# A change to a kernel

A Trainium2 kernel in Tile. Each change is traced through the code before it is run; then its result is given, and at the end why.

## The inputs

From the reference program:

~~~python
kernel_name = 'mk_adj_resnorm_d2_adj_512_ad221b'
def setup_inputs(seed: int = 0):
    np.random.seed(seed)
    _w = jnp.asarray
    def _rec_inputs():
        import jax
        import jax.numpy as jnp
        _gk = jax.random.key(seed)
        x = -0.0003929 + 0.9999 * jax.random.normal(jax.random.fold_in(_gk, 1), (64, 256, 512), jnp.float32)
        _w = (1.0 + jnp.arange(256, dtype=jnp.float32)) ** -0.5
        _w = _w / _w.mean()
        _pij = jnp.clip(0.125 * _w[:, None] * _w[None, :], 0.0, 1.0)
        _a = jax.random.uniform(jax.random.fold_in(_gk, 2), (64, 256, 256)) < _pij
        _a = jnp.logical_or(_a, jnp.swapaxes(_a, -1, -2))
        _a = jnp.logical_or(_a, jnp.eye(256, dtype=bool))
        _af = _a.astype(jnp.float32)
        _af = _af * jax.random.uniform(jax.random.fold_in(_gk, 3), (64, 256, 256), jnp.float32, 0.05, 1)
        adj = _af
        _nm = jnp.ones((64, 256), dtype=bool)
        nodemask = jnp.where(_nm, 1.0, 0.0).astype(jnp.float32)
        return x, adj, nodemask
    x, adj, nodemask = _rec_inputs()
    def _L0_gnn_setup():
        import jax, jax.numpy as jnp
        import numpy as np
        B, N, F_IN, F_HID, F_OUT = (32, 1024, 512, 512, 512)
        def _gcn_layer(x, adj, W, b):
            support = jnp.einsum('bnf,fh->bnh', x, W)
            return jnp.einsum('bnm,bmh->bnh', adj, support) + b
        key = jax.random.key(seed)
        ks = jax.random.split(key, 8)
        def xavier(k, fan_in, fan_out):
            bound = float(np.sqrt(6.0 / (fan_in + fan_out)))
            return jax.random.uniform(k, (fan_in, fan_out), jnp.float32, -bound, bound)
        return {'batch_graph': jax.random.normal(ks[0], (B, N, F_IN), jnp.float32), 'adj': jax.random.uniform(ks[1], (B, N, N), jnp.float32), 'W1': xavier(ks[2], F_IN, F_HID), 'b1': jnp.zeros((F_HID,), jnp.float32), 'W2': xavier(ks[3], F_HID, F_HID), 'b2': jnp.zeros((F_HID,), jnp.float32), 'W3': xavier(ks[4], F_HID, F_OUT), 'b3': jnp.zeros((F_OUT,), jnp.float32)}
    _L0_gnn_all = _L0_gnn_setup()
    _L0_gnn_in = {k: v for k, v in _L0_gnn_all.items() if k in ('W1', 'b1', 'W2', 'b2', 'W3', 'b3', )}
    del _L0_gnn_all
    def _L1_gnn_setup():
        import jax, jax.numpy as jnp
        import numpy as np
        B, N, IN_DIM, ATT_DIM = (2, 8192, 512, 512)
        key = jax.random.key(seed)
        k1, k2, k3, k4 = jax.random.split(key, 4)
        X = jax.random.normal(k1, (B, N, IN_DIM), dtype=jnp.float32)
        adj = jax.random.uniform(k2, (B, N, N), dtype=jnp.float32)
        mask = jnp.ones((B, N), dtype=jnp.float32)
        Wqk = jax.random.normal(k3, (IN_DIM, 2 * ATT_DIM), dtype=jnp.float32) / np.sqrt(IN_DIM)
        Wv = jax.random.normal(k4, (IN_DIM, IN_DIM), dtype=jnp.float32) / np.sqrt(IN_DIM)
        return {'X': X, 'adj': adj, 'mask': mask, 'Wqk': Wqk, 'Wv': Wv}
    _L1_gnn_all = _L1_gnn_setup()
    _L1_gnn_in = {k: v for k, v in _L1_gnn_all.items() if k in ('Wqk', 'Wv', )}
    del _L1_gnn_all
    return {
        "x": x,
        "adj": adj,
        "nodemask": nodemask,
        "L0_gnn_W1": _L0_gnn_in["W1"],
        "L0_gnn_b1": _L0_gnn_in["b1"],
        "L0_gnn_W2": _L0_gnn_in["W2"],
        "L0_gnn_b2": _L0_gnn_in["b2"],
        "L0_gnn_W3": _L0_gnn_in["W3"],
        "L0_gnn_b3": _L0_gnn_in["b3"],
        "L1_gnn_Wqk": _L1_gnn_in["Wqk"],
        "L1_gnn_Wv": _L1_gnn_in["Wv"],
    }
~~~

## The kernel

This version passes the check below.

~~~python
import math
from contextlib import ExitStack
import concourse.bass as bass
import concourse.tile as tile
from concourse import mybir
from concourse.masks import make_identity
from concourse._compat import with_exitstack
FP = mybir.dt.float32
AF = mybir.ActivationFunctionType
OP = mybir.AluOpType
AX = mybir.AxisListType
P = 128
PAIR = 2
G = PAIR
@with_exitstack
def gcn_then_graph_attention(ctx: ExitStack, tc: tile.TileContext, xT, xN, adjT, mask, W1, b1, W2, b2, W3, b3,
                             WqT, WkT, Wv, out):
    nc = tc.nc
    NPAIR = xT.shape[0]
    N, D = 256, 512
    NH, DC = N // P, D // P
    HD = D // 2
    EPS = 1e-5
    ISCALE = 1.0 / math.sqrt(D)
    KEYS = ("T1", "T2", "T3", "T4")
    const = ctx.enter_context(tc.tile_pool(name="const", bufs=1))
    pool = ctx.enter_context(tc.tile_pool(name="work", bufs=1))
    small = ctx.enter_context(tc.tile_pool(name="small", bufs=2))
    dram = ctx.enter_context(tc.tile_pool(name="dram", bufs=2, space=bass.MemoryType.DRAM))
    psum = ctx.enter_context(tc.tile_pool(name="psum", bufs=8, space=bass.MemoryType.PSUM))
    E = mybir.EngineType
    ctx.enter_context(tc.manual_schedule(engines={E.PE, E.DVE, E.Activation, E.Pool, E.SP}))
    def bank(shape=(P, G, N)):
        return psum.tile(list(shape), FP, name="ps", tag="ps")
    def tmp():
        return pool.tile([P, D], FP, name="tmp", bufs=6)
    def add(o, a, b):
        nc.vector.tensor_tensor(o, a, b, op=OP.add)
    def padd(o, a, b, op=OP.add):
        nc.gpsimd.tensor_tensor(o, a, b, op=op)
    def load_xT(i, between=None):
        t = pool.tile([P, DC, G, N], FP, name="xT", bufs=1)
        src = xT[i].rearrange("p (c g n) -> p c g n", c=DC, g=G)
        if between is None:
            nc.sync.dma_start(t, src)
        else:
            nc.sync.dma_start(t[:, 2:], src[:, 2:])
            between()
            nc.sync.dma_start(t[:, :2], src[:, :2])
        return [t[:, :2], t[:, 2:]]
    def load_adj(i):
        t = pool.tile([P, NH, G, N], FP, name="aT", bufs=2)
        nc.sync.dma_start(t, adjT[i].rearrange("p (k g n) -> p k g n", k=NH, g=G))
        return t
    def load_x(i):
        t = pool.tile([P, G, NH, D], FP, name="x", tag="x", bufs=1)
        nc.sync.dma_start(t, xN[i].rearrange("p (g h f) -> p g h f", g=G, h=NH))
        return t
    def b_steps(B, Ts, eng):
        sub = OP.subtract
        for o, a, b in ((2, B[3], B[1]), (0, B[1], B[0]), (1, B[3], Ts[0]), (3, B[2], Ts[1])):
            eng.tensor_tensor(Ts[o], a, b, op=sub)
            yield
    def b_sums(B, Ts, eng):
        for _ in b_steps(B, Ts, eng):
            pass
    def shaped(shape):
        t = tmp()
        if len(shape) == 2:
            return t
        return t[:, :shape[1] * shape[2]].rearrange("p (a b) -> p a b", a=shape[1])
    def seven(mm, shape, c11, c12, c21, c22, plus=None):
        x = bank(shape)
        mm(1, x, True)
        t1 = shaped(shape)
        nc.scalar.copy(t1, x)
        if plus is not None:
            padd(t1, t1, plus[0])
        yield
        v = bank(shape)
        mm(7, v, True)
        yield
        mm(6, x, False)
        u = shaped(shape)
        nc.scalar.copy(u, x)
        yield
        y = bank(shape)
        mm(2, y, True)
        c11(y, t1)
        yield
        mm(5, x, False)
        q = shaped(shape)
        nc.scalar.copy(q, x)
        if plus is not None:
            padd(q, q, plus[2])
        else:
            c22(v, q)
        yield
        mm(3, x, False)
        if plus is not None:
            c22(v, q)
            padd(u, u, plus[1])
        c12(x)
        yield
        mm(4, v, False)
        c21(v, u)
        yield
    def load_w(w, n):
        q = [tmp().rearrange("p (c f) -> p c f", c=2) if b == 1 else
             const.tile([P, 2, HD], FP, name=f"w{n}_{b}") for b in range(4)]
        ts = [const.tile([P, 2, HD], FP, name=f"w{n}_{s}") for s in KEYS]
        def load(b):
            k, j = 1 - b // 2, b % 2
            nc.sync.dma_start(q[b], w[k * HD:(k + 1) * HD, j * HD:(j + 1) * HD].rearrange("(c p) f -> p c f", p=P))
        def begin():
            for b in (0, 3, 1):
                load(b)
        def end():
            load(2)
            yield from b_steps(q, ts, nc.vector)
            wl[n] = {1: q[0], 2: q[2], 3: q[3], 4: ts[3], 5: ts[0], 6: ts[1], 7: ts[2]}
        return begin, end
    ident = const.tile([P, P], FP, name="ident")
    make_identity(nc, ident)
    def warm(n):
        ps = bank((P, P))
        for _ in range(n):
            nc.tensor.matmul(ps, lhsT=ident, rhs=ident, start=True, stop=True)
    warm(10)
    wl = {}
    begin, end = load_w(W1, 1)
    xTs = load_xT(0, begin)
    for _ in end():
        pass
    aTs = {0: load_adj(0)}
    bcol = []
    for n, b in ((1, b1), (2, b2)):
        t = const.tile([P, DC], FP, name=f"b{n}")
        nc.sync.dma_start(t, b)
        bcol.append(t)
    b3b = const.tile([P, D], FP, name="b3b")
    mask_t = const.tile([P, NH, NPAIR * G], FP, name="mask_t")
    mask_s = const.tile([P, NH, NPAIR * G], FP, name="mask_s")
    eps = const.tile([P, 1], FP, name="eps")
    nc.vector.memset(eps, EPS)
    def prepare():
        for n, w in ((2, W2), (3, W3)):
            begin, end = load_w(w, n)
            begin()
            yield from end()
        aTs[1] = load_adj(1)
        nc.sync.dma_start(b3b, b3.partition_broadcast(P))
        nc.sync.dma_start(mask_t, mask.rearrange("p (h b) -> p h b", h=NH))
        yield
        nc.vector.tensor_scalar(mask_s, mask_t, ISCALE, None, op0=OP.mult)
        yield from make_m()
    OUTER = ((1, 2), (6, 5), (7, 4), (3,))
    INNER = (1, 7, 6, 2, 5, 3, 4)
    STEPS = "ab" * 7 + "cd" * 7
    place = {n: k for k, n in enumerate(n for q in OUTER for n in q)}
    w_dram = [dram.tile([P, 7, len(q), HD], FP, name=f"mv_{k}", bufs=1) for k, q in enumerate(OUTER)]
    uses = []
    for k in STEPS:
        q = "abcd".index(k)
        uses.append((q, sum(u[0] == q for u in uses)))
    RING = 7
    ring = {}
    def fetch(k):
        if k < NPAIR * len(uses):
            q, n = uses[k % len(uses)]
            t = pool.tile([P, 2, HD], FP, name="ring", bufs=RING)
            nc.sync.dma_start(t[:, :len(OUTER[q])], w_dram[q][:, n])
            ring[k] = t
    def make_m():
        wq = pool.tile([P, DC, D], FP, name="wqT", tag="r", bufs=1)
        wk = pool.tile([P, DC, D], FP, name="wkT", tag="T", bufs=1)
        for d in range(DC):
            for t, w in ((wq, WqT), (wk, WkT)):
                nc.sync.dma_start(t[:, d], w[d * P:(d + 1) * P, :])
        m = pool.tile([P, 2, 2, D], FP, name="m", tag="v", bufs=1)
        v = pool.tile([P, 2, 2, D], FP, name="wv", tag="gt", bufs=1)
        nc.sync.dma_start(v, Wv.rearrange("(k c p) f -> p k c f", k=2, p=P))
        yield
        for f in range(DC):
            pt = bank((P, D))
            for d in range(DC):
                for j in range(DC):
                    nc.tensor.matmul(pt[:, j * P:(j + 1) * P], lhsT=wq[:, d, f * P:(f + 1) * P],
                                     rhs=wk[:, d, j * P:(j + 1) * P], start=(d == 0 and j == 0),
                                     stop=(d == DC - 1), skip_group_check=True)
            nc.scalar.copy(m[:, f // 2, f % 2, :], pt)
            yield
        t12 = pool.tile([P, 2, 2, D], FP, name="t12", tag="r", bufs=1)
        t34 = pool.tile([P, 2, 2, D], FP, name="t34", tag="T", bufs=1)
        sub = OP.subtract
        for o, a, b, op in ((t12[:, 0], v[:, 0], m[:, 0], sub), (t12[:, 1], m[:, 1], t12[:, 0], OP.add),
                            (t34[:, 0], m[:, 1], m[:, 0], sub), (t34[:, 1], v[:, 1], t12[:, 1], sub)):
            for c in range(2):
                nc.vector.tensor_tensor(o[:, c], a[:, c], b[:, c], op=op)
                yield
        B = {1: v[:, 0], 2: v[:, 1], 3: m[:, 1], 4: t34[:, 1], 5: t12[:, 0], 6: t12[:, 1], 7: t34[:, 0]}
        at = {n: k for k, n in enumerate(INNER)}
        for q, outer in enumerate(OUTER):
            for k, n in enumerate(outer):
                w = pool.tile([P, 7, HD], FP, name="w7", tag=("Za", "Ia")[place[n] % 2], bufs=1)
                blk = [B[n][:, c, j * HD:(j + 1) * HD] for c in range(2) for j in range(2)]
                for i, b in ((1, blk[0]), (2, blk[2]), (3, blk[3])):
                    nc.scalar.copy(w[:, at[i]], b)
                yield from b_steps(blk, [w[:, at[i]] for i in (5, 6, 7, 4)], nc.vector)
                nc.sync.dma_start(w_dram[q][:, :, k], w)
                yield
        for k in range(RING):
            fetch(k)
    def a_sums(blk, eng=nc.gpsimd):
        S = [pool.tile([P, 2, G, P], FP, name="S", tag="S", bufs=8) for _ in range(4)]
        sub = OP.subtract
        def first():
            eng.tensor_tensor(S[2], blk(0, 0), blk(1, 0), op=sub)
        def rest():
            eng.tensor_tensor(S[0], blk(1, 0), blk(1, 1), op=OP.add)
            eng.tensor_tensor(S[1], S[0], blk(0, 0), op=sub)
        def last():
            eng.tensor_tensor(S[3], blk(0, 1), S[1], op=sub)
        return {1: blk(0, 0), 2: blk(0, 1), 4: blk(1, 1), 5: S[0], 6: S[1], 7: S[2], 3: S[3]}, first, rest, last
    def lower_first(hT):
        return lambda h, k: hT[1 - k][:, :, :, h * P:(h + 1) * P]
    def support(src, w, last=None):
        C = [[pool.tile([P, G, HD], FP, name="sup", tag="sup", bufs=7) for _ in range(2)] for _ in range(2)]
        def mm(n, ps, first):
            for g in range(G):
                for c in range(2):
                    nc.tensor.matmul(ps[:, g], lhsT=src[n][:, c, g], rhs=w[n][:, c],
                                     start=(first and g == 0 and c == 0), stop=(g == G - 1 and c == 1),
                                     skip_group_check=True)
        steps = seven(mm, (P, G, HD), lambda y, t: add(C[0][0], y, t), lambda x: nc.scalar.copy(C[0][1], x),
                      lambda v, t: add(C[1][0], v, t), lambda v, t: add(C[1][1], v, t))
        for _ in range(2):
            next(steps)
            yield
        if last is not None:
            last()
        yield from steps
        return C
    def aggregate(C, aT, b):
        hT = [pool.tile([P, 2, G, N], FP, name="hT", tag="act", bufs=2) for _ in range(2)]
        src, first, rest, last = a_sums(lower_first(hT))
        for c in (2, 3, 0, 1):
            ps = bank()
            for g in range(G):
                for k in range(NH):
                    nc.tensor.matmul(ps[:, g], lhsT=C[k][c // 2][:, g, (c % 2) * P:(c % 2 + 1) * P],
                                     rhs=aT[:, k, g], start=(g == 0 and k == 0), stop=(g == G - 1 and k == NH - 1),
                                     skip_group_check=True)
            nc.scalar.activation(hT[c // 2][:, c % 2], ps, AF.Relu, bias=b[:, c:c + 1])
            if c == 3:
                first()
            if c == 1:
                rest()
            yield
        return src, last
    def adj_sums(aT, put):
        S = pool.tile([P, 4, G, P], FP, name="aS", bufs=1)
        blk = lambda i, k: aT[:, k, :, i * P:(i + 1) * P]
        sub = OP.subtract
        padd(S[:, 0], blk(1, 0), blk(1, 1))
        yield
        padd(S[:, 1], S[:, 0], blk(0, 0), sub)
        yield
        padd(S[:, 2], blk(0, 0), blk(1, 0), sub)
        yield
        padd(S[:, 3], blk(0, 1), S[:, 1], sub)
        put["aS"] = {1: blk(0, 0), 2: blk(0, 1), 4: blk(1, 1), 5: S[:, 0], 6: S[:, 1], 7: S[:, 2], 3: S[:, 3]}
    def t_sums(B):
        T = pool.tile([P, 4, G, HD], FP, name="T", tag="T", bufs=1)
        Ts = [T[:, k] for k in range(4)]
        b_sums((B[0][0], B[0][1], B[1][0], B[1][1]), Ts, nc.gpsimd)
        return Ts
    def adj_times(aS, B, Ts, c11, c12, c21, c22, plus=None):
        mov = {1: B[0][0], 2: B[1][0], 3: B[1][1], 4: Ts[3], 5: Ts[0], 6: Ts[1], 7: Ts[2]}
        def mm(n, ps, first):
            for g in range(G):
                nc.tensor.matmul(ps[:, g], lhsT=aS[n][:, g], rhs=mov[n][:, g], start=(first and g == 0),
                                 stop=(g == G - 1), skip_group_check=True)
        yield from seven(mm, (P, G, HD), c11, c12, c21, c22, plus=plus)
    def inv_std(mvt, n=G):
        sd = small.tile([P, NH, n], FP, name="sd")
        nc.scalar.activation(sd, mvt[:, :, :, 1], AF.Sqrt, bias=eps)
        rs = small.tile([P, NH, n], FP, name="rs")
        nc.vector.reciprocal(rs, sd)
        nb = small.tile([P, NH, n], FP, name="nb")
        nc.vector.scalar_tensor_tensor(nb, mvt[:, :, :, 0], -1.0, rs, op0=OP.mult, op1=OP.mult)
        return rs, nb
    def softmax_rows(w, gs):
        n = len(gs)
        pw = bank((n, N))
        for h in range(NH):
            nc.tensor.transpose(pw[:, h * P:(h + 1) * P], w[:, h, gs[0]:gs[0] + n], ident)
        nmax = small.tile([n, 1], FP, name="nmax")
        nc.vector.tensor_reduce(nmax, pw, AX.X, OP.max, negate=True)
        e = small.tile([n, N], FP, name="e", bufs=1)
        tot = small.tile([n, 1], FP, name="tot")
        nc.scalar.activation(e, pw, AF.Exp, bias=nmax, accum_out=tot)
        rtot = small.tile([n, 1], FP, name="rtot")
        nc.vector.reciprocal(rtot, tot)
        nc.vector.tensor_scalar(e, e, rtot, None, op0=OP.mult)
        return e
    def softmax_cols(sm, gs):
        n = len(gs)
        ps = bank((P, NH, n))
        for h in range(NH):
            nc.tensor.transpose(ps[:, h, :], sm[:, h * P:(h + 1) * P], ident[:n, :n])
        s = small.tile([P, NH, n], FP, name="s", bufs=2)
        nc.vector.tensor_copy(s, ps)
        return s
    def front(i, hT, src, aT, put):
        C = yield from support(src, wl[1])
        if i + 1 < NPAIR:
            put["xT"] = load_xT(i + 1)
        src, last = yield from aggregate(C, aT, bcol[0])
        C = yield from support(src, wl[2], last)
        src, last = yield from aggregate(C, aT, bcol[1])
        put["x"] = load_x(i)
        return (yield from support(src, wl[3], last))
    def sums(i, aT, put):
        fs = [lambda: None] * 3
        if i + 1 < NPAIR:
            put["S"], *fs = a_sums(lower_first(put["xT"]))
        for f in fs:
            f()
            yield
        x = put["x"]
        for g in range(G):
            for h in range(NH):
                padd(x[:, g, h, :], x[:, g, h, :], b3b)
                yield
        yield from adj_sums(aT, put)
    def back(i, C, aS, x, end, put):
        Ts = t_sums(C)
        r = pool.tile([P, G, NH, D], FP, name="r", bufs=1)
        xb = lambda h, j: x[:, :, h, j * HD:(j + 1) * HD]
        rb = lambda h, j: r[:, :, h, j * HD:(j + 1) * HD]
        st = small.tile([P, NH, G, 6], FP, name="st")
        mvt = small.tile([P, NH, G, 2], FP, name="mvt")
        def block(o, a, b, h=None):
            add(o, a, b)
            if h is not None:
                for g in range(G):
                    nc.vector.bn_stats(st[:, h, g], r[:, g, h, :])
                for g in range(G):
                    nc.vector.bn_aggr(mvt[:, h, g], st[:, h, g])
        yield from adj_times(aS, C, Ts, lambda y, t: add(rb(0, 0), y, t), lambda x: block(rb(0, 1), x, xb(0, 1), 0),
                             lambda v, t: block(rb(1, 0), v, t, 1), lambda v, t: add(rb(1, 1), v, t),
                             plus=(xb(0, 0), xb(1, 0), xb(1, 1)))
        rs, nb = inv_std(mvt)
        yield
        b = i * G
        mrs = small.tile([P, NH, G], FP, name="mrs")
        nc.vector.tensor_tensor(mrs, rs, mask_t[:, :, b:b + G], op=OP.mult)
        mnb = small.tile([P, NH, G], FP, name="mnb")
        nc.vector.tensor_tensor(mnb, nb, mask_t[:, :, b:b + G], op=OP.mult)
        xm = pool.tile([P, G, NH, D], FP, name="xm", tag="x", bufs=1)
        def apply(h, g):
            nc.scalar.activation(xm[:, g, h, :], r[:, g, h, :], AF.Identity, scale=mrs[:, h, g:g + 1],
                                 bias=mnb[:, h, g:g + 1])
            nc.vector.tensor_scalar(r[:, g, h, :], r[:, g, h, :], rs[:, h, g:g + 1], nb[:, h, g:g + 1],
                                    op0=OP.mult, op1=OP.add)
        hg = [(h, g) for h in range(NH) for g in range(G)]
        xmb = [[xm[:, :, h, j * HD:(j + 1) * HD] for j in range(2)] for h in range(2)]
        if end:
            warm(20)
            x1T = pool.tile([P, 2, 2, G, N], FP, name="x1T", bufs=1)
            x1b = lambda h, k: x1T[:, k, :, :, h * P:(h + 1) * P]
            for h, g in hg:
                apply(h, g)
            yield
            Ts = t_sums(xmb)
            for h, g in hg:
                yield
                pt = bank((P, 2, 2, P))
                for c in range(DC):
                    nc.tensor.transpose(pt[:, c // 2, c % 2], r[:, g, h, c * P:(c + 1) * P], ident)
                (nc.scalar.copy if h else nc.vector.tensor_copy)(x1T[:, :, :, g, h * P:(h + 1) * P], pt)
        else:
            tr = pool.tile([P, 4, 32, NH, 2, 2, G], FP, name="tr", tag="gt", bufs=1)
            x1T = pool.tile([P, P, NH, 2, 2, G], FP, name="x1T", bufs=1)
            x1b = lambda h, k: x1T[:, :, h, k].rearrange("p n c g -> p c g n")
            for h, g in hg:
                apply(h, g)
                for k in range(2):
                    nc.vector.transpose(tr[:, :, :, h, k, :, g].rearrange("p q j c -> p c q j"),
                                        r[:, g, h, k * HD:(k + 1) * HD].rearrange("p (c q j) -> p c q j", c=2, q=4))
                yield
            via = dram.tile([4, P, D], FP, name="via")
            nc.sync.dma_start(via.rearrange("q p e -> p q e"), tr.rearrange("p q j h k c g -> p q (j h k c g)"))
            for q in range(4):
                nc.sync.dma_start(x1T[q * 32:(q + 1) * 32].rearrange("p (a j) h k c g -> p a (j h k c g)", a=4),
                                  via[q].rearrange("(a i) e -> i a e", a=4))
            yield
            Ts = t_sums(xmb)
        yield
        gt = pool.tile([P, NH, G, D], FP, name="gt", tag="gt", bufs=1)
        gb = lambda h, j: gt[:, h, :, j * HD:(j + 1) * HD]
        def gather():
            steps = adj_times(aS, xmb, Ts, lambda y, t: add(gb(0, 0), y, t), lambda x: nc.scalar.copy(gb(0, 1), x),
                              lambda v, t: add(gb(1, 0), v, t), lambda v, t: add(gb(1, 1), v, t))
            for n, _ in enumerate(steps):
                if n == 6:
                    put["gt"] = gt
                    if i + 2 < NPAIR:
                        aTs[i + 2] = load_adj(i + 2)
                yield
        put["G"] = gather()
        w = small.tile([P, NH, G], FP, name="w", bufs=2)
        put["M"] = attention(i, x1b, w, r, put)
    def attention(i, x1b, w, r, put):
        half = lambda n, s: pool.tile([P, 4 - s, 4, P], FP, name=n, tag=f"{n}{'ab'[s]}", bufs=1)
        Z = [half("Z", s) for s in range(2)]
        I = [pool.tile([P, 4, 4 - s, P], FP, name="I", tag=f"I{'ab'[s]}", bufs=1) for s in range(2)]
        zo = lambda o: Z[o // 4][:, o % 4]
        z = lambda n: zo(place[n]).rearrange("p (c g) n -> p c g n", c=2)
        sub = OP.subtract
        for n, b in ((1, x1b(0, 0)), (2, x1b(0, 1)), (4, x1b(1, 1))):
            nc.scalar.copy(z(n), b)
        for o, a, b, op in ((z(5), x1b(1, 0), x1b(1, 1), OP.add), (z(6), z(5), z(1), sub), (z(7), z(1), x1b(1, 0), sub),
                            (z(3), z(2), z(6), sub)):
            nc.vector.tensor_tensor(o, a, b, op=op)
        yield
        for s in range(2):
            padd(I[s][:, 2], Z[s][:, :, 0], Z[s][:, :, 1], sub)
            padd(I[s][:, 0], Z[s][:, :, 1], Z[s][:, :, 3])
            padd(I[s][:, 1], I[s][:, 0], Z[s][:, :, 0], sub)
            padd(I[s][:, 3], Z[s][:, :, 2], I[s][:, 1], sub)
            yield
        left = {n: (lambda o, k=k: zo(o)[:, k]) for n, k in ((1, 0), (2, 2), (4, 3))}
        left.update({n: (lambda o, k=k: I[o // 4][:, k, o % 4]) for n, k in ((5, 0), (6, 1), (7, 2), (3, 3))})
        at = [i * len(uses)]
        def inner(q, R, more=None):
            outer = OUTER[q]
            def mm(n, ps, first):
                wt = ring.pop(at[0])
                for k, o in enumerate(outer):
                    nc.tensor.matmul(ps[:, k], lhsT=left[n](place[o]), rhs=wt[:, k], start=(first and k == 0),
                                     stop=(k == len(outer) - 1), skip_group_check=True)
                fetch(at[0] + RING)
                at[0] += 1
            if more is None:
                c12, plus = lambda x: nc.scalar.copy(R[:, :, 0, 1], x), None
            else:
                c12 = lambda x: add(R[:, :, 0, 1], x, more[:, :, 0, 1])
                plus = (more[:, :, 0, 0], more[:, :, 1, 0], more[:, :, 1, 1])
            return seven(mm, (P, len(outer), HD), lambda y, t: add(R[:, :, 0, 0], y, t), c12,
                         lambda v, t: add(R[:, :, 1, 0], v, t), lambda v, t: add(R[:, :, 1, 1], v, t), plus=plus)
        v = pool.tile([P, G, NH, D], FP, name="v", tag="v", bufs=1)
        flat = lambda R: R.rearrange("p g j f -> p g (j f)")
        def score(R, h, g):
            t = put["gt"][:, h, g, :]
            b = i * G + g
            nc.vector.scalar_tensor_tensor(t, R[:, g].rearrange("p j f -> p (j f)"), mask_s[:, h, b:b + 1], t,
                                           op0=OP.mult, op1=OP.mult, accum_out=w[:, h, g:g + 1])
        def results(g):
            score(C[:, 0], 1, g)
            yield
            score(B[:, 0], 0, g)
            yield
            add(v[:, g, 1], flat(C[:, 0])[:, g], flat(C[:, 1])[:, g])
            put[g] = r, v, w
            yield
        R = {k: pool.tile([P, 2, G, 2, HD], FP, name="R", tag=t, bufs=1) for k, t in (("a", "T"), ("b", "x1T"))}
        A, B = R["a"], R["b"]
        run = {k: inner("ab".index(k), R[k]) for k in "ab"}
        for n, k in enumerate(STEPS):
            if n == 14:
                add(B[:, 0], B[:, 0], A[:, 0])
                yield
                nc.vector.tensor_tensor(B[:, 0], B[:, 0], B[:, 1], op=sub)
                yield
                add(v[:, :, 0], flat(A[:, 0]), flat(A[:, 1]))
                yield
                C = pool.tile([P, 2, G, 2, HD], FP, name="R", tag="Za", bufs=1)
                run.update(c=inner(2, C, B), d=inner(3, B[:, :1], B[:, :1]))
            if n == 26:
                yield from results(0)
            next(run[k])
            yield
        yield from results(1)
    def finish(i, prev, gs=range(G)):
        r, v, w = prev
        n = len(gs)
        sm = softmax_rows(w, gs)
        yield
        s = softmax_cols(sm, gs)
        for k, g in enumerate(gs):
            for h in range(NH):
                nc.vector.scalar_tensor_tensor(v[:, g, h], v[:, g, h], s[:, h, k:k + 1], r[:, g, h, :],
                                               op0=OP.mult, op1=OP.add)
        yield
        st = small.tile([P, NH, n, 6], FP, name="st")
        mvt = small.tile([P, NH, n, 2], FP, name="mvt")
        for k, g in enumerate(gs):
            for h in range(NH):
                nc.vector.bn_stats(st[:, h, k], v[:, g, h])
                yield
        for k in range(n):
            for h in range(NH):
                nc.vector.bn_aggr(mvt[:, h, k], st[:, h, k])
        rs, nb = inv_std(mvt, n)
        yield
        for k, g in enumerate(gs):
            for h in range(NH):
                nc.scalar.activation(v[:, g, h], v[:, g, h], AF.Identity, scale=rs[:, h, k:k + 1],
                                     bias=nb[:, h, k:k + 1])
                yield
            nc.sync.dma_start(out[i, :, g * NH * D:(g + 1) * NH * D].rearrange("p (h f) -> p h f", h=NH), v[:, g])
    ORDER = ("BFFFEFFEBEFBBBFBFBBFBFEFBFBFBEBBBGFEGSFFEGGFEGEEFEMFMFFFGMMGSMEMMMMMMMMMMMSMMMMMMFSM"
             "FMMFSMMMMFFSMMMSEMMSMFMFSMSMSMM")
    START = ("BFFBBFFFBFBBBBFBBFBBBBBBBFBFBBFFBBBBBBBFFBFBBBFBFBBFBBFBBBFFBFBBBBFBBFFBFBBBBBFSBBBB"
             "SSSBBFSSBSFSBSBSBBBSBSB")
    END = ("BEEBEEBEEBBBBEBBBBEBEEBBBGGEMMBBMGGMEMGMMGMBMMMGMMMMMMMMMMMMMMMMMMMMMMMMXMMMMMXXMMYX"
           "XMMMXMYMMMYYXXYXYXXMYYYXYYY")
    def run(order, **gens):
        res = {}
        for k in order + "FSBGMEXY" * 90:
            if k in gens and k not in res:
                try:
                    next(gens[k])
                except StopIteration as e:
                    res[k] = e.value
        assert len(res) == len(gens)
        return res
    def later(put, f):
        yield from f(put)
    state = prev = None
    xS, *fs = a_sums(lower_first(xTs))
    for f in fs:
        f()
    for i in range(NPAIR + 1):
        gens, put, done = {}, {}, {}
        if i < NPAIR:
            gens["F"] = front(i, xTs, xS, aTs[i], put)
            gens["S"] = sums(i, aTs[i], put)
        if i == 0:
            gens["B"] = prepare()
        else:
            gens["B"] = back(i - 1, *state, i == NPAIR, done)
            for k in "GM":
                gens[k] = later(done, lambda d, k=k: d[k])
        if prev is not None:
            gens["E"] = finish(i - 2, prev)
        if i == NPAIR:
            for g, k in enumerate("XY"):
                gens[k] = later(done, lambda d, g=g: finish(NPAIR - 1, d[g], [g]))
        order = START if i == 0 else ORDER if i < NPAIR else END
        res = run(order.replace(" ", ""), **gens)
        prev = done.get(1)
        if i < NPAIR:
            state = (res["F"], put["aS"], put["x"])
            xTs, xS = put.get("xT"), put.get("S")
def kernel(**inputs):
    import numpy as np
    import concourse.bacc as bacc
    from concourse.bass_utils import run_bass_kernel_spmd
    a = {k: np.asarray(v) for k, v in inputs.items()}
    B, N, D = a["x"].shape
    NP = B // PAIR
    x6 = a["x"].reshape(NP, PAIR, 2, P, D)
    aj = a["adj"].reshape(NP, PAIR, N, 2, P)
    D2 = a["L1_gnn_Wqk"].shape[1] // 2
    col = lambda b: b.reshape(D // P, P).T
    feeds = {
        "xT": a["x"].reshape(NP, PAIR, N, D // P, P).transpose(0, 4, 3, 1, 2).reshape(NP, P, -1),
        "xN": x6.transpose(0, 3, 1, 2, 4).reshape(NP, P, -1),
        "adjT": aj.transpose(0, 4, 3, 1, 2).reshape(NP, P, -1),
        "mask": a["nodemask"].reshape(B, 2, P).transpose(2, 1, 0).reshape(P, -1),
        "W1": a["L0_gnn_W1"], "b1": col(a["L0_gnn_b1"]), "W2": a["L0_gnn_W2"], "b2": col(a["L0_gnn_b2"]),
        "W3": a["L0_gnn_W3"], "b3": a["L0_gnn_b3"],
        "WqT": a["L1_gnn_Wqk"][:, :D2].T, "WkT": a["L1_gnn_Wqk"][:, D2:].T, "Wv": a["L1_gnn_Wv"],
    }
    nc = bacc.Bacc("TRN2", target_bir_lowering=False, num_devices=1)
    arrays, args = {}, []
    for name, v in feeds.items():
        v = np.ascontiguousarray(v)
        arrays[f"in_{name}"] = v
        args.append(nc.dram_tensor(f"in_{name}", v.shape, mybir.dt.from_np(v.dtype), kind="ExternalInput").ap())
    args.append(nc.dram_tensor("out_0", (NP, P, PAIR * 2 * D), FP, kind="ExternalOutput").ap())
    with tile.TileContext(nc) as tc:
        gcn_then_graph_attention(tc, *args)
    r = run_bass_kernel_spmd(nc, [arrays], core_ids=[0])
    o = r.results[0]["out_0"].reshape(NP, P, PAIR, 2, D)
    return np.ascontiguousarray(o.transpose(0, 2, 3, 1, 4).reshape(B, N, D))
~~~

## The check

Each version is built for the chip and then run in the instruction-level simulator with its race detector on. The run must end, and the outputs must be finite and agree with the reference within bounds. A version can fail by a data race, a semaphore race, a deadlock, NaN or inf, wrong values, a read of memory that it has not written, or a refusal by the build. The simulator fills memory that was never written with NaN and refuses most reads of bytes that still belong to an earlier tile. Tile gives a tile its slot at its first write; tiles of one tag take their slots in the order in which the code first writes them, while other ready work may be reordered; a deadlock over slots is found when the kernel is built.

## Change 1, to the kernel above

~~~diff
--- before.py
+++ after.py
@@ -336,7 +336,7 @@
         yield from adj_sums(aT, put)
     def back(i, C, aS, x, end, put):
         Ts = t_sums(C)
-        r = pool.tile([P, G, NH, D], FP, name="r", bufs=1)
+        r = pool.tile([P, G, NH, D], FP, name="r", tag="xT" if end else "r", bufs=1)
         xb = lambda h, j: x[:, :, h, j * HD:(j + 1) * HD]
         rb = lambda h, j: r[:, :, h, j * HD:(j + 1) * HD]
         st = small.tile([P, NH, G, 6], FP, name="st")
@@ -368,8 +368,8 @@
         xmb = [[xm[:, :, h, j * HD:(j + 1) * HD] for j in range(2)] for h in range(2)]
         if end:
             warm(20)
-            x1T = pool.tile([P, 2, 2, G, N], FP, name="x1T", bufs=1)
-            x1b = lambda h, k: x1T[:, k, :, :, h * P:(h + 1) * P]
+            x1T = [pool.tile([P, 2, G, N], FP, name="x1T", tag="act", bufs=2) for _ in range(2)]
+            x1b = lambda h, k: x1T[k][:, :, :, h * P:(h + 1) * P]
             for h, g in hg:
                 apply(h, g)
             yield
@@ -379,7 +379,8 @@
                 pt = bank((P, 2, 2, P))
                 for c in range(DC):
                     nc.tensor.transpose(pt[:, c // 2, c % 2], r[:, g, h, c * P:(c + 1) * P], ident)
-                (nc.scalar.copy if h else nc.vector.tensor_copy)(x1T[:, :, :, g, h * P:(h + 1) * P], pt)
+                for k in range(2):
+                    (nc.scalar.copy if h else nc.vector.tensor_copy)(x1T[k][:, :, g, h * P:(h + 1) * P], pt[:, k])
         else:
             tr = pool.tile([P, 4, 32, NH, 2, 2, G], FP, name="tr", tag="gt", bufs=1)
             x1T = pool.tile([P, P, NH, 2, 2, G], FP, name="x1T", bufs=1)
@@ -511,21 +512,19 @@
                                      bias=nb[:, h, k:k + 1])
                 yield
             nc.sync.dma_start(out[i, :, g * NH * D:(g + 1) * NH * D].rearrange("p (h f) -> p h f", h=NH), v[:, g])
-    ORDER = ("BFFFEFFEBEFBBBFBFBBFBFEFBFBFBEBBBGFEGSFFEGGFEGEEFEMFMFFFGMMGSMEMMMMMMMMMMMSMMMMMMFSM"
-             "FMMFSMMMMFFSMMMSEMMSMFMFSMSMSMM")
-    START = ("BFFBBFFFBFBBBBFBBFBBBBBBBFBFBBFFBBBBBBBFFBFBBBFBFBBFBBFBBBFFBFBBBBFBBFFBFBBBBBFSBBBB"
-             "SSSBBFSSBSFSBSBSBBBSBSB")
-    END = ("BEEBEEBEEBBBBEBBBBEBEEBBBGGEMMBBMGGMEMGMMGMBMMMGMMMMMMMMMMMMMMMMMMMMMMMMXMMMMMXXMMYX"
-           "XMMMXMYMMMYYXXYXYXXMYYYXYYY")
-    def run(order, **gens):
+    ORDER = "BFFFEFFEBEFBBBFBFBBFBFEFBFBFBEBBBGFEGSFFEGGFEGEEFEMFMFFFGMMGSMEMMMMMMMMMMMSMMMMMMFSMFMMFSMMMMFFSMMMSEMMSMFMFSMSMSMM"
+    START = "BFFBBFFFBFBBBBFBBFBBBBBBBFBFBBFFBBBBBBBFFBFBBBFBFBBFBBFBBBFFBFBBBBFBBFFBFBBBBBFSBBBBSSSBBFSSBSFSBSBSBBBSBSB"
+    LAST = "BFFFEFFEBEFBBBFBFBBFBFEFBFBFBEBBBGFEGSFFEGGFEGEEFEMFMFFFGMMGSMEMMMMMMMMMMMSMMMMMMFSMFMMFSMFFSSESFFSSS"
+    END = "BNBNBBNNBNNBNNBNNBNNNNNNNNNNNNNNEBEBEBEBEBEBEBEBEEEEEGGEMMBBMGGMEMGMMGMBMMMGMMMMMMMMMMMMMMMMMMMMMMMMXMMMMMXXMMYXXMMMXMYMMMYYXXYXYXXMYYYXYYY"
+    def run(order, rest, **gens):
         res = {}
-        for k in order + "FSBGMEXY" * 90:
+        for k in order + rest * 90:
             if k in gens and k not in res:
                 try:
                     next(gens[k])
                 except StopIteration as e:
                     res[k] = e.value
-        assert len(res) == len(gens)
+        assert all(k in res for k in rest if k in gens)
         return res
     def later(put, f):
         yield from f(put)
@@ -545,13 +544,17 @@
             for k in "GM":
                 gens[k] = later(done, lambda d, k=k: d[k])
         if prev is not None:
-            gens["E"] = finish(i - 2, prev)
-        if i == NPAIR:
+            gens["E"] = later(prev, lambda d, i=i: finish(i - 2, d[1]))
+        if i < NPAIR - 1:
+            res = run(ORDER if i else START, "FSBGME", **gens)
+        elif i < NPAIR:
+            res = run(LAST, "FSBGE", **gens)
+            rest = gens["M"]
+        else:
             for g, k in enumerate("XY"):
                 gens[k] = later(done, lambda d, g=g: finish(NPAIR - 1, d[g], [g]))
-        order = START if i == 0 else ORDER if i < NPAIR else END
-        res = run(order.replace(" ", ""), **gens)
-        prev = done.get(1)
+            run(END, "NBGMEXY", N=rest, **gens)
+        prev = done if i else None
         if i < NPAIR:
             state = (res["F"], put["aS"], put["x"])
             xTs, xS = put.get("xT"), put.get("S")
~~~

### Trace

1. The diff, hunk by hunk.
 - `r` of the last `back` moves from tag `r` to tag `xT` (bufs=1).
 - The end-branch `x1T` becomes two tiles of tag `act` (bufs=2) instead of one of tag `x1T`; `x1b` indexes the list.
 - The evacuation of `pt` becomes two copies, one per `k`.
 - The order strings change: `LAST` is new, `END` gets a new head, and `run` takes `rest`.
 - `E` is created lazily from `prev`, now a dict. At i=31 the unfinished `M` is kept as `rest` and run as `N` at i=32.

2. Sizes. NPAIR is 32. `xT` is [P,4,2,256] fp32, 8 KiB per partition, and `r` is [P,2,2,512], also 8 KiB. `hT` and each new `x1T` are [P,2,2,256], 4 KiB. A tile without `tag` goes by its name, as the existing sharing of `r` and `x1T` requires. No tag grows, so there is no space question.

3. How far does M get in `LAST`? Its Ms number 5 before the `E` that ends `MMGSME`, then 11, 6, 1, 2, 1: 26. `attention` yields three times, then n=0..13 (M4–M17), then the three yields at n==14 (M18–M20), then n=14 as M21. So M26 is n=19, with c and d each after step 3. Left over: n=20..25 (6), `results(0)` (3), n=26 and 27 (2), `results(1)` (3): 14 yields. `put[1]` is set in the 14th.

4. Does the first `E` of `END` find `d[1]`? The head `BNBNBBNNBNNBNNBNNB` gives 10 Ns and the following run of Ns is longer than 4, so N14 and the StopIteration precede the first E. `later(prev, ...)` receives the dict of i=31, the same `done` that attention(30) fills. For i=1, `prev` is None (`done if i else None`), so there is no E; for i=2, `d[1]` was set in i=1. No KeyError.

5. Does `G` find `d["G"]`? The last `back` needs: B1–B7 `adj_times`, B8 `inv_std`, B9 applies, B10 `t_sums`, B11–B14 transposes, B15 `put`. `END` has 8 Bs in its head and 8 in the EB pairs, 16 before `GG`. It is set. From `GGEMM` on, the string keeps the old END's M, G, X and Y order, so X and Y still find `d[0]` and `d[1]`.

6. Tag `xT`: is r(31) written while xT(31) is in use? xT(31) is read by `a_sums` in i=30 and by the first `support` of front(31). r(31) is first written at B4 of i=32, and no further xT is loaded (`if i + 1 < NPAIR`). Meanwhile r(30) stays in tag `r` for finish(30); nothing later asks for that tag. This move is needed, because E(30) now follows B.

7. Tag `act`: the last hT pair is read by the third `support` of front(31), done in i=31. x1T[0] and x1T[1] are first written at B11. Both slots are free. All 16 (k,c,g,h) blocks are written over B11–B14: `x1T[k][:, :, g, h*P..]` is [P,2,128], and `pt[:, k]` is [P,2,128], the same mapping as before. M reads `x1b` after B15. Vector and Scalar may read fp32 PSUM, and both copies for one `pt` are on one engine.

8. Tag `x1T`: R b of pair 30 is read by `score(B...)` up to N13. With the old allocation x1T(31) would sit between; now the next user is R b(31), written in M(31), after N. Closed.

9. Tag `T`: A(30) is last read at M20 (`add(v[:, :, 0], ...)`), inside `LAST`. T(31) is first written at B1 of `END`. Later, A(31) is first written at M10, before G7 reads `Ts[3]` in the text. The add on Vector then waits for Tensor; Tensor only goes through M11's matmuls and on to G7, whose operands come from an earlier load and earlier Pool work. No cycle arises, and this suffix is unchanged.

10. Other single-slot tags. `Za` holds C(30) until N14, and Z(31) is written at M1, later. `Zb` and `Ib`, read by c and d, are rewritten only in M(31). `gt`(30) is read until N13; the end branch allocates no `tr`, and gt(31) is written from G on. `v`(30) is read until finish(30) sends its output at E12; 13 Es precede `GG`, and v(31) is written at M20. `x`: xm(31) is written at B9, after `plus` last reads x at B7.

11. Can `tmp` (6) run out with c and d suspended? Per `seven`: t1 lives in steps 1–4, u in 3–7, q in 5–6. In `LAST`, M21 t1c, M22 t1d, F23 t1F, M25 uc, F25 uF, M26 ud: 6 live. F26 frees t1F, then F27 takes qF: 6 again. F28 and F29 free qF and uF. In `END`, four are held; B1 makes 5; N1 and N2 free t1c and t1d, with B2 between; B3 takes uB (4), B4 frees t1B, N3 and N4 take q (5), B5 makes 6, N5 and N6 free two. It never asks for a seventh.

12. Would strict rotation of slots deadlock here (qF on t1c)? In the original ORDER the banks are taken xc, xd, xF, vc, vF, vd, yc, yd, then yF at F26, before xc is read at c's step 6. Under rotation that ninth bank would wait on xc, and Tensor would block its own release. That version passes, so a slot comes from those free. The question closes.

13. PSUM: two banks held by each of c and d, two by F or B, plus one transient y: 7 of 8. By E1, N is done and B has finished `adj_times`, so the transposes, `warm(20)` and softmax banks fit.

14. `small` tags of 2: `rs` and `nb` of back(31) are written at B8 and read at B9; finish(30) takes its own at E7, X and Y afterwards. `st` and `mvt` of back(31) are last read by B8. w(30) is complete by N13, w(31) takes the other slot. `e` (bufs=1) is finished at E2, before X.

15. Ring: N pops 30·28+20 on and calls `fetch(at[0] + RING)`, so the order of keys runs on into pair 31, whose M starts after N. The 7 slots are refilled after each use as before.

16. i=31: F23 `load_x` still follows G7, the last reader of xm(30), and S4 still follows F23; aS(31) is first written at S8, after G7. `rest` "FSBGE" leaves M suspended, and the new assert does not ask for it.

17. Forecast: no fault found. The riskiest new access is qF in `tmp` while c and d are suspended; F26's `add(C[0][0], y, t)` frees the slot it takes. Residual doubt lies in the hand counts of the strings and the tight pool of 6.

Verdict before the run: it passes the check (chance of passing: 88 in 100).

### Result

The version passed the check.

## Why change 1 passed

A near version deadlocked:

~~~text
DeadlockException: Deadlock detected!
Tile v_18620 (needed by I-18723, InstTensorTensor from kernel.py::38) is waiting for a slot of tag 'v' (without tag= or offset=, a tile's tag is its name) of pool 'work' (bufs=1); all of that tag's slots are held by v_18189.
If the tiles on a line above must be live at the same time, raise bufs= for their tag or give some of them another tag.
  line 588, in kernel: with tile.TileContext(nc) as tc:
~~~

From that version to this one:

~~~diff
--- before.py
+++ after.py
@@ -516,5 +516,5 @@
     START = "BFFBBFFFBFBBBBFBBFBBBBBBBFBFBBFFBBBBBBBFFBFBBBFBFBBFBBFBBBFFBFBBBBFBBFFBFBBBBBFSBBBBSSSBBFSSBSFSBSBSBBBSBSB"
     LAST = "BFFFEFFEBEFBBBFBFBBFBFEFBFBFBEBBBGFEGSFFEGGFEGEEFEMFMFFFGMMGSMEMMMMMMMMMMMSMMMMMMFSMFMMFSMFFSSESFFSSS"
-    END = "BNBNBBNNBNNBNNBNNBNNNNNNNNNNNNNNEEBBBBBBBBGEGEEMMBBMGEGEMEMGEMMGEMBMMMGEMMMMMMMMMMMMMMMMMMMMMMMMXMMMMMXXMMYXXMMMXMYMMMYYXXYXYXXMYYYXYYY"
+    END = "BNBNBBNNBNNBNNBNNBNNNNNNNNNNNNNNEBEBEBEBEBEBEBEBEEEEEGGEMMBBMGGMEMGMMGMBMMMGMMMMMMMMMMMMMMMMMMMMMMMMXMMMMMXXMMYXXMMMXMYMMMYYXXYXYXXMYYYXYYY"
     def run(order, rest, **gens):
         res = {}
~~~

The tightest place is tag `v` (`bufs=1`). `finish(30)` takes 12 turns; the twelfth holds the second `nc.sync.dma_start(out[i, ...` and is the last reader of v(30). `attention` for pair 31 first writes the new `v` on its 20th M, through `add(v[:, :, 0], flat(A[:, 0]), flat(A[:, 1]))`.

In this version 8 E's in `EBEBEBEBEBEBEBEB` and 5 in `EEEEE` make 13 before `GG`, so the release is issued before any M of pair 31.

The near string holds 11 E's before its long run of M's and none after. The twelfth falls into the appended `rest * 90`, after the whole string. The message shows this: an `InstTensorTensor`, I-18723, needs v_18620 while v_18189 holds the only slot.

The cycle likely closes on the SP queue under `manual_schedule`: X ends at its eighth turn and the string contains 12 X's, so the out DMA of X, which needs the new `v`, precedes the out DMA of the twelfth E. The message names the slot, not the queue.

The deciding rule comes from the code and the message: with `bufs=1`, a new tile waits for the old one's last reader, which must not stand behind work that needs the new tile.

On a chip. No chip run of this version is shown, and a pass in the simulator leaves that open.

The trace in hindsight. The forecast was right. Step 10 decided it: "`v`(30) is read until finish(30) sends its output at E12; 13 Es precede `GG`"; both numbers recount. One statement in that step is false: "after `plus` last reads x at B7". The last reads of `x` are at B6, in `padd(u, u, plus[1])` and `c12`; B7 runs only `mm(4, v, False)` and `c21`. B9 still follows. Step 17 ranked `tmp` as riskiest, while the near run shows `v` was the closer limit; the `tmp` count in step 11 recounts and the pass settles its doubt in the checker. Step 16 is false where it calls G7 "the last reader of xm(30)": G7 runs `mm(4, v, False)`, which reads `Ts[3]`, and the last read of `xm` is `mm(3, x, False)` at G6; F23 still follows. Step 11 frees qF one turn late: `support` passes no `plus`, so `c22(v, q)` reads qF already at F27, and the peak stays at 6. No step rested on left-out lines.

To carry over. When an order string is rewritten so that one generator drains beside the next, count the turns up to the old single-slot tile's last reader, a trailing output DMA included, and check that they fit in the string before the turn that first writes the new tile.
